# A change to a kernel

A Trainium2 kernel in raw Bass. Each change is traced through the code before it is run; then its result is given, and at the end why.

## The inputs

The reference program's inputs, by name, type and shape:

~~~text
x: float32 [128, 128, 256]
ctx_1024: float32 [128, 128, 256]
L0_xattn_ln1_g: float32 [256]
L0_xattn_ln1_b: float32 [256]
L0_xattn_ln2_g: float32 [256]
L0_xattn_ln2_b: float32 [256]
L0_xattn_ln3_g: float32 [256]
L0_xattn_ln3_b: float32 [256]
L0_xattn_a1_wq: float32 [256, 256]
L0_xattn_a1_wk: float32 [256, 256]
L0_xattn_a1_wv: float32 [256, 256]
L0_xattn_a1_wo: float32 [256, 256]
L0_xattn_a1_bo: float32 [256]
L0_xattn_a2_wq: float32 [256, 256]
L0_xattn_a2_wk: float32 [256, 256]
L0_xattn_a2_wv: float32 [256, 256]
L0_xattn_a2_wo: float32 [256, 256]
L0_xattn_a2_bo: float32 [256]
L0_xattn_ff_w1: float32 [256, 2048]
L0_xattn_ff_b1: float32 [2048]
L0_xattn_ff_w2: float32 [1024, 256]
L0_xattn_ff_b2: float32 [256]
L0_xattn_d_q1: float32 [1]
L0_xattn_d_k1: float32 [1]
L0_xattn_d_v1: float32 [1]
L0_xattn_d_w1: float32 [1]
L0_xattn_d_q2: float32 [1]
L0_xattn_d_k2: float32 [1]
L0_xattn_d_v2: float32 [1]
L0_xattn_d_w2: float32 [1]
~~~

## The kernel

This version passes the check below.

~~~python
from contextlib import ExitStack
import concourse.bass as bass
from concourse import mybir
F32, F32R, BF16, F16 = mybir.dt.float32, mybir.dt.float32r, mybir.dt.bfloat16, mybir.dt.float16
I8, U8, U16, I32 = mybir.dt.int8, mybir.dt.uint8, mybir.dt.uint16, mybir.dt.int32
ALU = mybir.AluOpType
ACT = mybir.ActivationFunctionType
AX = mybir.AxisListType
P = 128
NB, D, H = 128, 256, 16
DH = D // H
C = D // P
GS = 4
TOK = GS * P
NG = NB // GS
FF = 4 * D
FB = FF // P
EPS = 1e-5
SCALE = DH ** -0.5
FP16_1024 = 0x6400
STEPS = 16
LOOP = 10
ACT_SUMS = (1, 1, 2, 1, 1, 1, 0, 1, 0, 1, 0, 1, 0, 1, 1, 1)
JOBS = [
    [("ctxT", 0), ("ctxT", 1), ("down", 2), ("wo2", 2)],
    [("k2", 0), ("down", 3)],
    [("k2", 1), ("wo2", 3), ("v2", 0)],
    [("v2", 1)],
    [("ln2T", 0), ("ln2T", 1), ("q2", 0)],
    [("ln3T", 0), ("ln3T", 1), ("q2", 1), ("wo1", 0)],
    [("gate", 0), ("gate", 1)],
    [("up", 0), ("up", 1), ("ln1T", 0), ("ln1T", 1), ("wo1", 1)],
    [("q1", 0), ("gate", 2), ("gate", 3)],
    [("up", 2), ("up", 3), ("wo1", 2)],
    [("q1", 1), ("gate", 4), ("gate", 5)],
    [("up", 4), ("up", 5), ("wo1", 3)],
    [("k1", 0), ("gate", 6), ("gate", 7)],
    [("up", 6), ("up", 7), ("k1", 1)],
    [("v1", 0), ("down", 0), ("wo2", 0)],
    [("v1", 1), ("down", 1), ("wo2", 1)],
]
FIRST_FULL = 3
def group_of(kind, arg):
    if kind in ("ln1T", "q1", "k1", "v1"):
        return 1
    if kind == "wo1":
        return 0
    if kind in ("ctxT", "k2", "v2", "ln2T", "q2"):
        return -1
    if kind == "wo2":
        return -1 if arg < 2 else -2
    if kind == "down":
        return -2 if arg < 2 else -3
    return -2
class Iteration:
    def __init__(self, i, like):
        self.i, self.like = i, like
        self.jobs = {}
        for step in JOBS:
            for kind, arg in step:
                if 0 <= like + group_of(kind, arg) < NG:
                    self.jobs[kind, arg] = len(self.jobs)
    def has(self, offset):
        return 0 <= self.like + offset < NG
    def step_jobs(self, t):
        return [j for j in JOBS[t] if j in self.jobs]
    def jobs_before(self):
        first = min(self.like, FIRST_FULL)
        before = sum(len(Iteration(k, k).jobs) for k in range(-1, first))
        if self.like <= FIRST_FULL:
            return before
        full = len(Iteration(FIRST_FULL, FIRST_FULL).jobs)
        if self.like < NG - 1:
            return (self.i - FIRST_FULL) * full + before
        return (NG - 1 - FIRST_FULL) * full + before + sum(len(Iteration(k, k).jobs) for k in range(NG - 1, self.like))
    def job(self, kind, arg):
        return self.jobs_before() + self.jobs[kind, arg]
    def bank(self, kind, arg):
        return self.jobs[kind, arg] % 2
    def has_duo(self, t):
        return self.has(0) if t < STEPS // 2 else self.has(-1)
    def duo(self, t):
        if self.like == 0:
            return t
        if self.like == NG:
            return STEPS * (NG - 1) + t
        return self.i * STEPS + (t - STEPS // 2)
    def earlier(self):
        return Iteration(self.i - 1, self.like - 1)
    def ahead(self, t):
        return (self, t) if t < STEPS else (Iteration(self.i + 1, self.like + 1), t - STEPS)
    def back(self, t):
        return (self, t) if t >= 0 else (self.earlier(), t + STEPS)
def build(nc, a, out):
    ctx = ExitStack()
    with ctx:
        def sb(name, shape, dt):
            return ctx.enter_context(nc.sbuf_tensor(name, shape, dt))
        def sem(name):
            return ctx.enter_context(nc.semaphore(name))
        def split(name, shape):
            return sb(name + "_hi", shape, F32R), sb(name + "_lo", shape, F32R)
        W = {k: split(k, [P, C, D]) for k in ("q1", "k1", "v1", "wo1", "q2", "k2", "v2", "wo2")}
        W["w1"] = split("w1", [P, C, 2 * FF])
        W["w2"] = split("w2", [P, FB, D])
        ln_g = sb("ln_g", [P, 3, C], F32)
        ln_b = sb("ln_b", [P, 3, C], F32)
        delta = sb("delta", [P, 8], F32)
        inv_delta = sb("inv_delta", [P, 8], F32)
        row_scale = sb("row_scale", [P, 6, C], F32)
        out_scale = sb("out_scale", [P, 2], F32)
        score_scale = sb("score_scale", [P, 2], F32)
        bias_row = sb("bias_row", [P, 3, D], F32)
        v1_bias = sb("v1_bias", [P, D], F32)
        qk_bias = sb("qk_bias", [P, 3, C], F32)
        ff_bias = sb("ff_bias", [P, 2 * FB], F32)
        half_parity = sb("half_parity", [P, 2], F32)
        ident_f = sb("ident_f", [P, P], F32)
        ident_b = sb("ident_b", [P, P], BF16)
        minus_1024 = sb("minus_1024", [P, P], BF16)
        minus_half = sb("minus_half", [P, GS], F32)
        xin = sb("xin", [P, GS, D], F32)
        xr = sb("xr", [P, GS, D], F32)
        xa = sb("xa", [P, GS, D], F32)
        xb2 = sb("xb2", [P, GS, D], F32)
        x2 = sb("x2", [P, GS, D], F32)
        xb3 = sb("xb3", [P, GS, D], F32)
        bn = sb("bn", [P, 3, GS, 6], F32)
        mv = sb("mv", [P, 3, GS, 2], F32)
        var_eps = sb("var_eps", [P, 3, GS], F32)
        rstd = sb("rstd", [P, 3, GS], F32)
        neg_mean = sb("neg_mean", [P, 3, GS], F32)
        offset = sb("offset", [P, 3, GS], F32)
        hq_hi, hq_lo = split("hq", [P, C, TOK])
        hf_hi, hf_lo = split("hf", [P, C, TOK])
        q8 = sb("q8", [P, 2, 2, TOK], I8)
        v8 = sb("v8", [P, 2, D], I8)
        qb = [sb(f"qb{s}", [P, C, TOK], BF16) for s in (1, 2)]
        km = [sb(f"km{s}", [P, C, 2, TOK], BF16) for s in (1, 2)]
        vp = [sb(f"vp{s}", [P, GS, 2, H // 2, 32], BF16) for s in (1, 2)]
        o_hi = sb("o_hi", [P, 2, C, P], F32R)
        o_lo = sb("o_lo", [P, 2, C, P], F32R)
        gelu = sb("gelu", [P, 4, TOK], F32)
        y_hi, y_lo = split("y", [P, FB, TOK])
        ex = sb("ex", [P, 2, 1024], F32)
        negmax = sb("negmax", [P, 2, 8], F32)
        shift = sb("shift", [P, 2, 8], F32)
        total = sb("total", [P, 2, 8], F32)
        inv_total = sb("inv_total", [P, 2, 8], F32)
        pn = sb("pn", [P, 2, 1024], U8)
        pt = sb("pt", [P, 2, 1024], U16)
        S = ctx.enter_context(nc.psum_tensor("S", [P, 4, 512], F32))
        pT = ctx.enter_context(nc.psum_tensor("pT", [P, 1024], BF16))
        O = ctx.enter_context(nc.psum_tensor("O", [P, 512], F32))
        L = [ctx.enter_context(nc.psum_tensor(f"L{b}", [P, 512], F32)) for b in range(2)]
        par_in = sem("par_in"); w_in = sem("w_in"); const_done = sem("const_done"); const_pool = sem("const_pool")
        par_done = sem("par_done"); w_raw_used = sem("w_raw_used"); w_step = sem("w_step")
        x_in = sem("x_in"); ctx_in = sem("ctx_in"); xr_in = sem("xr_in"); out_done = sem("out_done")
        job_done = sem("job_done")
        emptied = [sem(f"emptied{b}") for b in range(2)]
        scores_done = sem("scores_done"); turned = sem("turned"); pv_done = sem("pv_done")
        max_done = sem("max_done"); shift_done = sem("shift_done"); exp_done = sem("exp_done")
        total_done = sem("total_done"); inv_done = sem("inv_done"); norm_done = sem("norm_done")
        pt_done = sem("pt_done"); o_hi_done = sem("o_hi_done"); o_lo_done = sem("o_lo_done")
        hi_done = {k: sem(f"{k}_hi") for k in ("ctxT", "ln1T", "ln2T", "ln3T")}
        bn_done = [sem(f"bn_done{s}") for s in (1, 2, 3)]
        mv_done = [sem(f"mv_done{s}") for s in (1, 2, 3)]
        eps_done = [sem(f"eps_done{s}") for s in (1, 2, 3)]
        rstd_done = [sem(f"rstd_done{s}") for s in (1, 2, 3)]
        norm_x = [sem(f"norm_x{s}") for s in (1, 2, 3)]
        qk_cast = [sem(f"qk_cast{s}") for s in (1, 2)]
        v_cast = [sem(f"v_cast{s}") for s in (1, 2)]
        xb1_done = sem("xb1_done"); xb2_done = sem("xb2_done")
        xb3_done = sem("xb3_done")
        y_hi_done = sem("y_hi_done"); y_lo_done = sem("y_lo_done")
        pool_waited = sem("pool_waited"); dve_waited = sem("dve_waited"); sp_waited = sem("sp_waited")
        x_v = a["x"].rearrange("(g b) s d -> g s b d", b=GS)
        ctx_v = a["ctx_1024"].rearrange("(g b) s d -> g s b d", b=GS)
        out_v = out.rearrange("(g b) s d -> g s b d", b=GS)
        def of_group(view, g):
            if isinstance(g, int):
                return view[g]
            return view[bass.ds(g, 1)].rearrange("o s b d -> (o s) b d")
        def wait(eng, s, value):
            if not isinstance(value, int) or value > 0:
                eng.wait_ge(s, value)
        def run(eng, body):
            for i in range(-1, FIRST_FULL):
                body(Iteration(i, i))
            with eng.Fori(FIRST_FULL, NG - 1) as i:
                body(Iteration(i, LOOP))
            for i in range(NG - 1, NG + 3):
                body(Iteration(i, i))
        def half_before(it):
            if it.like == LOOP:
                return (it.i - FIRST_FULL) * (len(it.jobs) // 2) + Iteration(FIRST_FULL, FIRST_FULL).jobs_before() // 2
            return it.jobs_before() // 2
        def wait_emptied(eng, it, kind, arg):
            eng.wait_ge(emptied[it.bank(kind, arg)], half_before(it) + it.jobs[kind, arg] // 2 + 1)
        def wait_bank(eng, it, kind, arg):
            wait(eng, emptied[it.bank(kind, arg)], half_before(it) + it.jobs[kind, arg] // 2)
        def wait_all_before(eng, it):
            for b in range(2):
                wait(eng, emptied[b], half_before(it))
        def wait_x2(eng, it):
            wait_emptied(eng, it, "wo2", 3)
            if it.bank("wo2", 2) != it.bank("wo2", 3):
                wait_emptied(eng, it, "wo2", 2)
        def unit(it, t):
            if it.like == 0:
                return t // 2
            if it.like == NG:
                return (STEPS * (NG - 1) + t) // 2
            return it.i * (STEPS // 2) + (t - STEPS // 2) // 2
        def wo_unit(it, kind, s):
            if kind == "wo1":
                return it, 2 * s
            return (it, 8 + 2 * s) if s < 2 else (it.earlier(), 8 + 2 * s)
        def cast_order(kind, arg):
            return {"q1": 0, "k1": 2, "k2": 0, "q2": 2}[kind] + arg
        block = ctx.enter_context(nc.Block())
        stage = ex[:, :, :].rearrange("p r n -> p (r n)")
        w_dram = {
            "q1": "a1_wq", "k1": "a1_wk", "v1": "a1_wv", "wo1": "a1_wo",
            "q2": "a2_wq", "k2": "a2_wk", "v2": "a2_wv", "wo2": "a2_wo",
        }
        PIECES = [["q1", "k1", "v1", "wo1"], ["q2", "k2", "v2", "wo2"], ["w1", 0], ["w1", 1], ["w2"]]
        @block.sync
        def _(sp):
            sp.sem_inc(out_done, 16)
            with nc.allow_non_contiguous_dma(reason="small parameters, once"):
                for s in range(3):
                    sp.dma_start(ln_g[:, s, :], a[f"ln{s + 1}_g"].rearrange("(c p) -> p c", p=P)).then_inc(par_in, 16)
                    sp.dma_start(ln_b[:, s, :], a[f"ln{s + 1}_b"].rearrange("(c p) -> p c", p=P)).then_inc(par_in, 16)
                for n, k in enumerate(("q1", "k1", "v1", "w1", "q2", "k2", "v2", "w2")):
                    sp.dma_start(delta[:, n:n + 1], a[f"d_{k}"].rearrange("(o n) -> o n", o=1).to_broadcast([P, 1])).then_inc(par_in, 16)
                for n, k in enumerate(("a1_bo", "a2_bo", "ff_b2")):
                    sp.dma_start(bias_row[:, n, :], a[k].rearrange("(o n) -> o n", o=1).to_broadcast([P, D])).then_inc(par_in, 16)
                sp.dma_start(ff_bias[:, :], a["ff_b1"].rearrange("(m p) -> p m", p=P)).then_inc(par_in, 16)
            for n, piece in enumerate(PIECES):
                wait(sp, w_step, n)
                if piece[0] == "w1":
                    sp.dma_start(stage, a["ff_w1"][piece[1] * P:(piece[1] + 1) * P, :]).then_inc(w_in, 64)
                elif piece[0] == "w2":
                    sp.dma_start(stage.rearrange("p (f n) -> p f n", f=FB),
                                 a["ff_w2"].rearrange("(f p) n -> p f n", p=P)).then_inc(w_in, 64)
                else:
                    for j, k in enumerate(piece):
                        sp.dma_start(stage[:, j * C * D:(j + 1) * C * D].rearrange("p (c n) -> p c n", c=C),
                                     a[w_dram[k]].rearrange("(c p) n -> p c n", p=P)).then_inc(w_in, 16)
            def store(it, g, s):
                wait_emptied(sp, it, "down", 2 * s)
                sp.sem_inc(sp_waited, 1)
                wait_emptied(sp, it, "down", 2 * s + 1)
                sp.sem_inc(sp_waited, 1)
                sp.dma_start(of_group(out_v, g)[:, 2 * s:2 * s + 2, :], xb3[:, 2 * s:2 * s + 2, :]).then_inc(out_done, 16)
            def body(it):
                i = it.i
                if it.has(1):
                    wait(sp, job_done, it.job("ctxT", 1) + 1 if it.has(-1) else it.jobs_before())
                    sp.sem_inc(sp_waited, 1)
                    sp.dma_start(xin[:, :, :], of_group(x_v, i + 1)).then_inc(x_in, 16)
                if it.has(-3):
                    store(it, i - 3, 1)
                if it.has(0):
                    wait(sp, job_done, it.job("ln1T", 1) + 1 if it.has(1) else it.job("ctxT", 1) + 1)
                    sp.sem_inc(sp_waited, 1)
                    sp.dma_start(xin[:, :, :], of_group(ctx_v, i)).then_inc(ctx_in, 16)
                if it.has(1):
                    if it.has(0):
                        wait_emptied(sp, it, "wo1", 3)
                        sp.sem_inc(sp_waited, 1)
                        wait_emptied(sp, it, "wo1", 2)
                    sp.sem_inc(sp_waited, 1)
                    sp.dma_start(xr[:, :, :], of_group(x_v, i + 1)).then_inc(xr_in, 16)
                if it.has(-2):
                    store(it, i - 2, 0)
            run(sp, body)
            sp.wait_ge(out_done, NG * 2 * 16 + 16)
        @block.tensor
        def _(pe):
            bias_wide = gelu[:, 0, 0:C * P].rearrange("p (c n) -> p c n", c=C)
            pe.wait_ge(par_done, 1)
            for n, piece in enumerate(PIECES):
                pe.wait_ge(w_in, 64 * (n + 1))
                if piece[0] == "q1":
                    for j in range(2):
                        for m in range(C):
                            for c in range(C):
                                pe.matmul(L[0][:, j * C + m:j * C + m + 1],
                                          stage[:, (j * C + c) * D + m * P:(j * C + c) * D + (m + 1) * P],
                                          ln_b[:, 0, c:c + 1], start=c == 0, stop=c == C - 1)
                    for c in range(C):
                        last = pe.matmul(L[1][:, 0:D], bias_wide[:, c, :], stage[:, (2 * C + c) * D:(2 * C + c + 1) * D],
                                         start=c == 0, stop=c == C - 1)
                elif piece[0] == "q2":
                    for m in range(C):
                        for c in range(C):
                            last = pe.matmul(L[0][:, 2 * C + m:2 * C + m + 1], stage[:, c * D + m * P:c * D + (m + 1) * P],
                                             ln_b[:, 1, c:c + 1], start=c == 0, stop=c == C - 1)
                elif piece[0] == "w1":
                    c = piece[1]
                    for m in range(2 * FB):
                        last = pe.matmul(O[:, c * 2 * FB + m:c * 2 * FB + m + 1], stage[:, m * P:(m + 1) * P],
                                         ln_b[:, 2, c:c + 1], start=True, stop=True)
                else:
                    continue
                last.then_inc(w_raw_used, 1)
            pe.wait_ge(w_step, len(PIECES))
            def transposes(it, kind, c, src):
                for s in range(GS):
                    last = pe.transpose(L[it.bank(kind, c)][:, s * P:(s + 1) * P], src[:, s, c * P:(c + 1) * P], ident_f[:, :])
                last.then_inc(job_done, 1)
            def three_passes(dst, w, h, blocks, start_free=True):
                n = 0
                for c in range(blocks):
                    for x, y in ((0, 0), (0, 1), (1, 0)):
                        last = pe.matmul(dst, w(x, c), h(y, c), start=n == 0, stop=n == 3 * blocks - 1)
                        n += 1
                return last
            def feature_job(it, kind, arg, w, m, h):
                three_passes(L[it.bank(kind, arg)][:, :], lambda x, c: W[w][x][:, c, m * P:(m + 1) * P],
                             lambda y, c: h[y][:, c, :], C).then_inc(job_done, 1)
            def token_job(it, kind, arg, w, h, blocks):
                for s in range(2):
                    tok = slice((2 * arg + s) * P, (2 * arg + s + 1) * P)
                    last = three_passes(L[it.bank(kind, arg)][:, s * D:(s + 1) * D], lambda x, c: h[x][:, c, tok],
                                        lambda y, c: W[w][y][:, c, :], blocks)
                last.then_inc(job_done, 1)
            hq, hf, yy = (hq_hi, hq_lo), (hf_hi, hf_lo), (y_hi, y_lo)
            def wait_transposed(it, kind, arg, source):
                for c in range(C):
                    if it.bank(source, c) != it.bank(kind, arg):
                        wait_emptied(pe, it, source, c)
            def job(it, kind, arg):
                i = it.i
                wait_bank(pe, it, kind, arg)
                if kind == "ctxT":
                    pe.wait_ge(ctx_in, (i - 1) * 16 + 16)
                    transposes(it, kind, arg, xin)
                elif kind == "ln1T":
                    pe.wait_ge(norm_x[0], i + 2)
                    transposes(it, kind, arg, xin)
                elif kind == "ln2T":
                    pe.wait_ge(norm_x[1], i)
                    transposes(it, kind, arg, xa)
                elif kind == "ln3T":
                    pe.wait_ge(norm_x[2], i - 1)
                    transposes(it, kind, arg, x2)
                elif kind in ("q1", "k1", "q2", "k2"):
                    wait_transposed(it, kind, arg, {"q1": "ln1T", "k1": "ln1T", "q2": "ln2T", "k2": "ctxT"}[kind])
                    feature_job(it, kind, arg, kind, arg, hq)
                elif kind in ("v1", "v2"):
                    wait_transposed(it, kind, arg, {"v1": "ln1T", "v2": "ctxT"}[kind])
                    token_job(it, kind, arg, kind, hq, C)
                elif kind in ("gate", "up"):
                    wait_transposed(it, kind, arg, "ln3T")
                    feature_job(it, kind, arg, "w1", arg + (FB if kind == "gate" else 0), hf)
                elif kind == "down":
                    g = i + group_of(kind, arg)
                    pe.wait_ge(y_hi_done, (g + 1) * FB)
                    pe.wait_ge(y_lo_done, (g + 1) * FB)
                    tok = slice(arg * P, (arg + 1) * P)
                    three_passes(L[it.bank(kind, arg)][:, 0:D], lambda x, c: yy[x][:, c, tok],
                                 lambda y, c: W["w2"][y][:, c, :], FB).then_inc(job_done, 1)
                else:
                    src, step = wo_unit(it, kind, arg)
                    pe.wait_ge(o_lo_done, unit(src, step) + 1)
                    r = (step // 2) % 2
                    three_passes(L[it.bank(kind, arg)][:, 0:D], lambda x, c: (o_hi, o_lo)[x][:, r, c, :],
                                 lambda y, c: W[kind][y][:, c, :], C).then_inc(job_done, 1)
            def scores(it, t):
                n, att, s, hf_ = it.duo(t), t // 8, t // 2 % GS, t % 2
                wait(pe, exp_done, (n - 1) * 2)
                pe.wait_ge(qk_cast[att], (it.i - att + 1) * 4)
                for q in range(2):
                    p = 2 * hf_ + q
                    rows = slice(32 * p, 32 * p + 32)
                    for c in range(C):
                        last = pe.matmul(S[:, p, c * 256:(c + 1) * 256].rearrange("p (h k) -> p h k", h=2),
                                         qb[att][rows, c, s * P:(s + 1) * P], km[att][rows, c, :, s * P:(s + 1) * P],
                                         start=True, stop=True)
                last.then_inc(scores_done, 1)
            def turn(it, t):
                n, r = it.duo(t), t % 2
                pe.wait_ge(norm_done, n + 1)
                wait(pe, pt_done, n)
                pair = pn[:, r, :].bitcast(BF16)
                for m in range(4):
                    last = pe.transpose(pT[:, m * P:(m + 1) * P], pair[:, m * P:(m + 1) * P], ident_b[:, :])
                last.then_inc(turned, 1)
            def pv(it, t):
                n, att, s, hf_, r = it.duo(t), t // 8, t // 2 % GS, t % 2, t % 2
                if hf_ == 0:
                    wait(pe, o_lo_done, unit(it, t))
                    pe.wait_ge(v_cast[att], (it.i - att + 1) * 2)
                    for c in range(C):
                        for par in range(2):
                            pe.matmul(O[:, c * P:(c + 1) * P], vp[att][:, s, par, 4 * c:4 * c + 4, :].rearrange("p a n -> p (a n)"),
                                      minus_1024[:, :], start=(c, par) == (0, 0), stop=False, skip_group_check=True)
                pe.wait_ge(pt_done, n + 1)
                ptf = pt[:, r, :].bitcast(F16)
                for q in range(2):
                    p = 2 * hf_ + q
                    for c in range(C):
                        for par in range(2):
                            col = par * 512 + (2 * q + c) * P
                            last = pe.matmul(O[32 * p:32 * p + 32, c * P:(c + 1) * P],
                                             vp[att][:, s, par, 4 * c + p, :], ptf[:, col:col + P],
                                             start=False, stop=True, skip_group_check=True)
                last.then_inc(pv_done, 1)
            def body(it):
                for t in range(STEPS):
                    f, ft = it.ahead(t + 1)
                    if f.has_duo(ft):
                        scores(f, ft)
                    b, bt = it.back(t - 2)
                    jobs = it.step_jobs(t)
                    for j in jobs[:1]:
                        job(it, *j)
                    if b.has_duo(bt):
                        turn(b, bt)
                    for j in jobs[1:]:
                        job(it, *j)
                    if b.has_duo(bt):
                        pv(b, bt)
            run(pe, body)
        @block.scalar
        def _(act):
            scale_reg = [act.alloc_register(f"score_scale{s}") for s in (1, 2)]
            act.wait_ge(par_done, 1)
            for s in range(2):
                act.reg_load(scale_reg[s], score_scale[0:1, s:s + 1].bitcast(I32))
            def exps(it, t, q):
                n, r, att = it.duo(t), t % 2, t // 8
                if q == 0:
                    act.wait_ge(shift_done, n + 1)
                    wait(act, norm_done, n - 1)
                for h in range(4 * q, 4 * q + 4):
                    kw = {"accum_out": total[:, r, h:h + 1]} if q >= 2 - ACT_SUMS[t] else {}
                    last = act.activation(ex[:, r, h * P:(h + 1) * P], S[:, 2 * r + q, (h % 4) * P:(h % 4 + 1) * P],
                                          ACT.Exp, bias=shift[:, r, h:h + 1], scale=scale_reg[att], **kw)
                last.then_inc(exp_done, 1)
            def o_out(it, t):
                act.wait_ge(pv_done, it.duo(t) + 1)
                act.activation(o_hi[:, t // 2 % 2, :, :].rearrange("p c n -> p (c n)"), O[:, 0:C * P],
                               ACT.Copy).then_inc(o_hi_done, 1)
            def job(it, kind, arg):
                i, bank = it.i, it.bank(kind, arg)
                if kind in ("ctxT", "ln1T", "ln2T", "ln3T"):
                    act.wait_ge(job_done, it.job(kind, arg) + 1)
                    dst = hf_hi if kind == "ln3T" else hq_hi
                    act.activation(dst[:, arg, :], L[bank][:, :], ACT.Copy).then_inc(hi_done[kind], 1)
                elif kind in ("q1", "k1", "q2", "k2"):
                    st = int(kind[1]) - 1
                    g = i + group_of(kind, arg)
                    k = cast_order(kind, arg)
                    act.wait_ge(job_done, it.job(kind, arg) + 1)
                    wait(act, qk_cast[st], g * 4 + k - 1)
                    col = {"q1": 0, "k1": 1, "q2": 2}.get(kind)
                    bias = 0.0 if col is None else qk_bias[:, col, arg:arg + 1]
                    act.activation(q8[:, st, k % 2, :], L[bank][:, :], ACT.Identity, bias=bias).then_inc(emptied[bank], 1)
                elif kind == "gate":
                    act.wait_ge(job_done, it.job(kind, arg) + 1)
                    wait(act, y_lo_done, (i - 2) * FB + arg - 3)
                    act.activation(gelu[:, arg % 4, :], L[bank][:, :], ACT.Gelu,
                                   bias=ff_bias[:, FB + arg:FB + arg + 1]).then_inc(emptied[bank], 1)
            def ln_norm(st, x, g):
                act.wait_ge(rstd_done[st], g + 1)
                for s in range(GS):
                    last = act.activation(x[:, s, :], x[:, s, :], ACT.Identity, scale=rstd[:, st, s:s + 1],
                                          bias=offset[:, st, s:s + 1])
                last.then_inc(norm_x[st], 1)
            def layer_norms(it, t):
                i = it.i
                if t == 3 and it.has(-1):
                    act.wait_ge(xb2_done, i)
                    ln_norm(1, xa, i - 1)
                if t == 3 and it.has(1):
                    ln_norm(0, xin, i + 1)
                if t == 4 and it.has(-2):
                    act.wait_ge(xb3_done, i - 1)
                    ln_norm(2, x2, i - 2)
            def body(it):
                for t in range(STEPS):
                    jobs = it.step_jobs(t)
                    early = 2 if jobs and jobs[0][0].endswith("T") else 0
                    for q in range(2):
                        if it.has_duo(t):
                            exps(it, t, q)
                        if q == 0:
                            for j in jobs[:early]:
                                job(it, *j)
                    b, bt = it.back(t - 3)
                    if bt % 2 and b.has_duo(bt):
                        o_out(b, bt)
                    for j in jobs[early:]:
                        job(it, *j)
                    layer_norms(it, t)
            run(act, body)
        @block.vector
        def _(dve):
            done = [0]
            def chain(ins):
                ins.then_inc(const_done, 1)
                done[0] += 1
                dve.wait_ge(const_done, done[0])
            chain(dve.memset(half_parity[:, 0:1], 0.0))
            chain(dve.memset(half_parity[:, 1:2], 1.0))
            for p in range(4):
                chain(dve.memset(half_parity[32 * p:32 * p + DH, 0:1], 1.0))
                chain(dve.memset(half_parity[32 * p:32 * p + DH, 1:2], 0.0))
            chain(dve.memset(minus_1024[:, :], -1024.0))
            chain(dve.memset(minus_half[:, :], -0.5))
            for s in range(2):
                chain(dve.memset(vp[s][:, :, :, :, :], 0.0))
            dve.wait_ge(par_in, 16 * 18)
            bias_wide = gelu[:, 0, 0:C * P].rearrange("p (c n) -> p c n", c=C)
            chain(dve.tensor_copy(bias_wide, ln_b[:, 0, :].unsqueeze(2).to_broadcast([P, C, P])))
            chain(dve.reciprocal(inv_delta[:, :], delta[:, :]))
            for n, (stg, d) in enumerate(((0, 0), (0, 1), (0, 2), (1, 4))):
                chain(dve.tensor_scalar(row_scale[:, n, :], ln_g[:, stg, :], inv_delta[:, d:d + 1], None, ALU.mult))
            for n, d in ((4, 5), (5, 6)):
                chain(dve.tensor_copy(row_scale[:, n, :], inv_delta[:, d:d + 1].to_broadcast([P, C])))
            for s in range(2):
                chain(dve.tensor_tensor(out_scale[:, s:s + 1], delta[:, 4 * s + 3:4 * s + 4], delta[:, 4 * s + 2:4 * s + 3], ALU.mult))
                chain(dve.tensor_scalar(score_scale[:, s:s + 1], delta[:, 4 * s:4 * s + 1], delta[:, 4 * s + 1:4 * s + 2], SCALE,
                                        ALU.mult, ALU.mult))
            dve.wait_ge(const_pool, 2)
            dve.tensor_copy(ident_b[:, :], ident_f[:, :]).then_inc(par_done, 1)
            def split_weight(name, src, sel, scale):
                hi, lo = W[name]
                for c, col in scale:
                    last = dve.tensor_scalar(src[:, c], src[:, c], col, None, ALU.mult)
                if scale:
                    chain(last)
                chain(dve.tensor_copy(sel(hi), src))
                return dve.tensor_tensor(sel(lo), src, sel(hi).bitcast(F32), ALU.subtract)
            used = 0
            for n, piece in enumerate(PIECES):
                dve.wait_ge(w_in, 64 * (n + 1))
                if piece[0] != "w2":
                    used += 1
                    dve.wait_ge(w_raw_used, used)
                if n == 0:
                    chain(dve.tensor_scalar(v1_bias[:, :], L[1][:, 0:D], inv_delta[:, 2:3], None, ALU.mult))
                    for j in range(2):
                        chain(dve.tensor_scalar(qk_bias[:, j, :], L[0][:, j * C:(j + 1) * C], inv_delta[:, j:j + 1], None, ALU.mult))
                if n == 1:
                    chain(dve.tensor_scalar(qk_bias[:, 2, :], L[0][:, 2 * C:3 * C], inv_delta[:, 4:5], None, ALU.mult))
                if n == 3:
                    for c in range(C):
                        chain(dve.tensor_tensor(ff_bias[:, :], O[:, c * 2 * FB:(c + 1) * 2 * FB], ff_bias[:, :], ALU.add))
                if piece[0] == "w1":
                    c = piece[1]
                    last = split_weight("w1", stage.rearrange("p (c n) -> p c n", c=1), lambda x: x[:, c:c + 1, :],
                                 [(0, ln_g[:, 2, c:c + 1])])
                elif piece[0] == "w2":
                    last = split_weight("w2", stage.rearrange("p (f n) -> p f n", f=FB), lambda x: x[:, :, :], [])
                else:
                    for j, k in enumerate(piece):
                        src = stage[:, j * C * D:(j + 1) * C * D].rearrange("p (c n) -> p c n", c=C)
                        if k[0] == "w":
                            cols = [(c, out_scale[:, n:n + 1]) for c in range(C)]
                        else:
                            rs = ("q1", "k1", "v1", "q2", "k2", "v2").index(k)
                            cols = [(c, row_scale[:, rs, c:c + 1]) for c in range(C)]
                        last = split_weight(k, src, lambda x: x[:, :, :], cols)
                last.then_inc(w_step, 1)
                dve.wait_ge(w_step, n + 1)
            def heads(ap):
                return ap.rearrange("p (h k) -> p h k", k=P)
            def row_max(it, t):
                n, r = it.duo(t), t % 2
                dve.wait_ge(scores_done, n + 1)
                wait(dve, exp_done, (n - 1) * 2)
                dve.tensor_reduce(negmax[:, r, :], heads(S[:, 2 * r:2 * r + 2, :].rearrange("p a n -> p (a n)")), AX.X, ALU.max,
                                  negate=True).then_inc(max_done, 1)
                dve.wait_ge(max_done, n + 1)
                dve.tensor_scalar(shift[:, r, :], negmax[:, r, :], score_scale[:, t // 8:t // 8 + 1], None,
                                  ALU.mult).then_inc(shift_done, 1)
            def total_count(it, t):
                made = [k for k in range(STEPS) if ACT_SUMS[k] < 2]
                done = len([k for k in made if k <= t])
                half = len([k for k in made if k < STEPS // 2])
                if it.like == 0:
                    return done
                return it.i * len(made) - (len(made) - half) + done - (half if it.like == NG else 0)
            def row_sum(it, t):
                n, r = it.duo(t), t % 2
                dve.wait_ge(exp_done, (n + 1) * 2)
                m = 8 - 4 * ACT_SUMS[t]
                if m:
                    dve.tensor_reduce(total[:, r, 0:m], heads(ex[:, r, 0:m * P]), AX.X, ALU.add).then_inc(total_done, 1)
                    dve.wait_ge(total_done, total_count(it, t))
                wait(dve, norm_done, n - 1)
                dve.reciprocal(inv_total[:, r, :], total[:, r, :]).then_inc(inv_done, 1)
            def unpack(it, t):
                n, r = it.duo(t), t % 2
                dve.wait_ge(turned, n + 1)
                wait(dve, pv_done, n - 1)
                pairs = pT[:, 0:512].bitcast(U16)
                dve.tensor_scalar(pt[:, r, 0:512], pairs, 255, FP16_1024, ALU.bitwise_and, ALU.bitwise_or)
                dve.tensor_scalar(pt[:, r, 512:1024], pairs, 8, FP16_1024, ALU.logical_shift_right,
                                  ALU.bitwise_or).then_inc(pt_done, 1)
            def o_out(it, t):
                r = t // 2 % 2
                dve.wait_ge(o_hi_done, unit(it, t) + 1)
                flat = lambda x: x[:, r, :, :].rearrange("p c n -> p (c n)")
                dve.tensor_tensor(flat(o_lo), O[:, 0:C * P], flat(o_hi).bitcast(F32), ALU.subtract).then_inc(o_lo_done, 1)
            def cast(it, kind, arg):
                st = int(kind[1]) - 1
                k = cast_order(kind, arg)
                wait_emptied(dve, it, kind, arg)
                last_scores(it, st)
                src = q8[:, st, k % 2, :]
                if kind[0] == "q":
                    dve.tensor_copy(qb[st][:, arg, :], src).then_inc(qk_cast[st], 1)
                else:
                    dve.tensor_scalar(km[st][:, arg, 0, :], src, half_parity[:, 0:1], None, ALU.mult)
                    dve.tensor_scalar(km[st][:, arg, 1, :], src, half_parity[:, 1:2], None,
                                      ALU.mult).then_inc(qk_cast[st], 1)
            def job(it, kind, arg):
                i, bank = it.i, it.bank(kind, arg)
                g = i + group_of(kind, arg)
                if kind in ("ctxT", "ln1T", "ln2T", "ln3T"):
                    dve.wait_ge(job_done, it.job(kind, arg) + 1)
                    dve.wait_ge(hi_done[kind], g * C + arg + 1)
                    hi, lo = (hf_hi, hf_lo) if kind == "ln3T" else (hq_hi, hq_lo)
                    dve.tensor_tensor(lo[:, arg, :], L[bank][:, :], hi[:, arg, :].bitcast(F32),
                                      ALU.subtract).then_inc(emptied[bank], 1)
                elif kind in ("v1", "v2"):
                    st = int(kind[1]) - 1
                    dve.wait_ge(job_done, it.job(kind, arg) + 1)
                    wait(dve, v_cast[0], v_casts(it, st, arg, 0))
                    wait(dve, v_cast[1], v_casts(it, st, arg, 1))
                    src = L[bank][:, :].rearrange("p (s n) -> p s n", s=2)
                    if st == 0:
                        dve.tensor_tensor(v8[:, :, :], src, v1_bias[:, :].unsqueeze(1).to_broadcast([P, 2, D]),
                                          ALU.add).then_inc(emptied[bank], 1)
                    else:
                        dve.tensor_copy(v8[:, :, :], src).then_inc(emptied[bank], 1)
                    wait_emptied(dve, it, kind, arg)
                    last_products(it, st)
                    for par in range(2):
                        v_in = v8[:, :, :].rearrange("p s (a h d) -> p s a h d", h=2, d=DH)[:, :, :, par, :]
                        v_out = vp[st][:, 2 * arg:2 * arg + 2, par, :, par * DH:(par + 1) * DH]
                        last = dve.tensor_copy(v_out, v_in)
                    last.then_inc(v_cast[st], 1)
                elif kind == "wo1":
                    dve.wait_ge(job_done, it.job(kind, arg) + 1)
                    dve.wait_ge(xb1_done, g + 1)
                    dve.tensor_tensor(xa[:, arg, :], L[bank][:, 0:D], xr[:, arg, :], ALU.add).then_inc(emptied[bank], 1)
                elif kind == "wo2":
                    dve.wait_ge(job_done, it.job(kind, arg) + 1)
                    dve.wait_ge(xb2_done, g + 1)
                    dve.tensor_tensor(x2[:, arg, :], L[bank][:, 0:D], xb2[:, arg, :], ALU.add).then_inc(emptied[bank], 1)
                elif kind == "up":
                    dve.wait_ge(job_done, it.job(kind, arg) + 1)
                    wait_emptied(dve, it, "gate", arg)
                    y = gelu[:, arg % 4, :]
                    dve.scalar_tensor_tensor(out=y, in0=L[bank][:, :], scalar=ff_bias[:, arg:arg + 1], in1=y, op0=ALU.add,
                                             op1=ALU.mult).then_inc(emptied[bank], 1)
                    wait_emptied(dve, it, kind, arg)
                    dve.tensor_copy(y_hi[:, arg, :], y).then_inc(y_hi_done, 1)
                elif kind == "down":
                    dve.wait_ge(job_done, it.job(kind, arg) + 1)
                    dve.wait_ge(xb3_done, g + 1)
                    dve.tensor_tensor(xb3[:, arg, :], L[bank][:, 0:D], xb3[:, arg, :], ALU.add).then_inc(emptied[bank], 1)
            def v_casts(it, st, arg, other):
                if other == st:
                    return (it.i + (1 if st == 0 else -1)) * 2 + arg
                if st == 0:
                    return it.i * 2 if it.has(-1) else 0
                return (it.i + 1) * 2 if it.has(0) else NG * 2
            def last_scores(it, st):
                if st == 0 and it.has(0):
                    dve.wait_ge(scores_done, it.duo(7) + 1)
                if st == 1 and it.earlier().has(-1):
                    dve.wait_ge(scores_done, it.earlier().duo(15) + 1)
            def last_products(it, st):
                if st == 0 and it.has(0):
                    dve.wait_ge(pv_done, it.duo(7) + 1)
                if st == 1 and it.earlier().has(-1):
                    dve.wait_ge(pv_done, it.earlier().duo(15) + 1)
            def ln_stats(it, st, x, g):
                for s in range(GS):
                    last = dve.bn_stats(bn[:, st, s, :], x[:, s, :])
                last.then_inc(bn_done[st], 1)
                dve.wait_ge(bn_done[st], g + 1)
                dve.sem_inc(dve_waited, 1)
                for s in range(GS):
                    last = dve.bn_aggr(mv[:, st, s, :], bn[:, st, s, :])
                last.then_inc(mv_done[st], 1)
            def late(it, t, kind, arg):
                jobs = it.step_jobs(t)
                n = len(jobs)
                while n > 0 and jobs[n - 1][0] in ("wo1", "wo2", "down") and jobs[n - 1] != ("wo2", 3):
                    n -= 1
                return (kind, arg) in jobs[n:]
            def layer_norms(it, t):
                i = it.i
                if t == 0 and it.has(-1):
                    wait_all_before(dve, it)
                    ln_stats(it, 1, xa, i - 1)
                if t == 2 and it.has(-2):
                    wait_x2(dve, it)
                    ln_stats(it, 2, x2, i - 2)
                if t == 1 and it.has(1):
                    dve.wait_ge(x_in, (i + 2) * 16)
                    ln_stats(it, 0, xin, i + 1)
            def body(it):
                for t in range(STEPS):
                    b1, t1 = it.back(t - 1)
                    b2, t2 = it.back(t - 2)
                    if b1.has_duo(t1):
                        row_sum(b1, t1)
                    for j in b1.step_jobs(t1):
                        if late(b1, t1, *j):
                            job(b1, *j)
                    f, ft = it.ahead(t + 1)
                    if f.has_duo(ft):
                        row_max(f, ft)
                    jobs = [j for j in it.step_jobs(t) if not late(it, t, *j)]
                    turns = 2 if jobs and jobs[0][0].endswith("T") else 0
                    for j in jobs[:turns]:
                        job(it, *j)
                    if b2.has_duo(t2):
                        unpack(b2, t2)
                    b3, t3 = it.back(t - 3)
                    if t3 % 2 and b3.has_duo(t3):
                        o_out(b3, t3)
                    for kind, arg in b1.step_jobs(t1):
                        if kind in ("q1", "k1", "q2", "k2"):
                            cast(b1, kind, arg)
                    for j in jobs[turns:]:
                        job(it, *j)
                    layer_norms(it, t)
            run(dve, body)
        @block.gpsimd
        def _(pool):
            pool.memset(ident_f[:, :], 0.0).then_inc(const_pool, 1)
            pool.wait_ge(const_pool, 1)
            pool.affine_select(out=ident_f[:, :], in_=ident_f[:, :], compare_op=ALU.not_equal, fill=1.0, base=0,
                               pattern=[[-1, P]], channel_multiplier=1).then_inc(const_pool, 1)
            pool.wait_ge(par_done, 1)
            def normalise(it, t):
                n, r, att = it.duo(t), t % 2, t // 8
                pool.wait_ge(inv_done, n + 1)
                wait(pool, turned, n - 1)
                pool.sem_inc(pool_waited, 1)
                view = pn[:, r, :].rearrange("p (m k h) -> p m h k", m=4, h=2)
                for h in range(8):
                    last = pool.tensor_scalar(view[:, h // 2, h % 2, :], ex[:, r, h * P:(h + 1) * P],
                                              inv_total[:, r, h:h + 1], inv_delta[:, 4 * att + 3:4 * att + 4],
                                              ALU.mult, ALU.mult)
                last.then_inc(norm_done, 1)
            def ln_rstd(it, st, g):
                pool.wait_ge(mv_done[st], g + 1)
                wait(pool, norm_x[st], g)
                pool.sem_inc(pool_waited, 1)
                pool.tensor_scalar(neg_mean[:, st, :], mv[:, st, :, 0], -1.0, None, ALU.mult)
                pool.tensor_scalar(var_eps[:, st, :], mv[:, st, :, 1], EPS, None, ALU.add).then_inc(eps_done[st], 1)
                pool.wait_ge(eps_done[st], 2 * g + 1)
                pool.tensor_tensor(rstd[:, st, :], var_eps[:, st, :], minus_half[:, :], ALU.pow).then_inc(eps_done[st], 1)
                pool.wait_ge(eps_done[st], 2 * g + 2)
                pool.tensor_tensor(offset[:, st, :], neg_mean[:, st, :], rstd[:, st, :], ALU.mult).then_inc(rstd_done[st], 1)
            def with_bias(dst, src, n):
                return pool.tensor_tensor(dst[:, :, :], src[:, :, :], bias_row[:, n, :].unsqueeze(1).to_broadcast([P, GS, D]),
                                          ALU.add)
            def body(it):
                i = it.i
                for t in range(STEPS):
                    b1, t1 = it.back(t - 1)
                    if t == 0 and it.has(0):
                        pool.wait_ge(xr_in, (i + 1) * 16)
                        with_bias(xr, xr, 0).then_inc(xb1_done, 1)
                    if b1.has_duo(t1):
                        normalise(b1, t1)
                    if t == 1 and it.has(-1):
                        ln_rstd(it, 1, i - 1)
                    if t == 2 and it.has(1):
                        ln_rstd(it, 0, i + 1)
                    if t == 2 and it.has(-1):
                        if it.has(-2):
                            wait_x2(pool, it)
                        else:
                            wait_all_before(pool, it)
                        with_bias(xb2, xa, 1).then_inc(xb2_done, 1)
                    if t == 3 and it.has(-2):
                        ln_rstd(it, 2, i - 2)
                        wait_x2(pool, it)
                        pool.wait_ge(out_done, (i - 2) * 32 + 16)
                        with_bias(xb3, x2, 2).then_inc(xb3_done, 1)
                    for kind, arg in it.step_jobs(t):
                        if kind == "up":
                            g = i - 2
                            pool.wait_ge(y_hi_done, g * FB + arg + 1)
                            pool.tensor_tensor(y_lo[:, arg, :], gelu[:, arg % 4, :], y_hi[:, arg, :].bitcast(F32),
                                               ALU.subtract).then_inc(y_lo_done, 1)
            run(pool, body)
_INS = ["x", "ctx_1024", "ln1_g", "ln1_b", "ln2_g", "ln2_b", "ln3_g", "ln3_b", "a1_wq", "a1_wk", "a1_wv", "a1_wo", "a1_bo",
        "a2_wq", "a2_wk", "a2_wv", "a2_wo", "a2_bo", "ff_w1", "ff_b1", "ff_w2", "ff_b2",
        "d_q1", "d_k1", "d_v1", "d_w1", "d_q2", "d_k2", "d_v2", "d_w2"]
def kernel(**inputs):
    import numpy as np
    import concourse.bacc as bacc
    from concourse.bass_utils import run_bass_kernel_spmd
    nc = bacc.Bacc("TRN2", target_bir_lowering=False, num_devices=1)
    arrays, aps = {}, {}
    for name in _INS:
        full = name if name in ("x", "ctx_1024") else "L0_xattn_" + name
        arr = np.ascontiguousarray(inputs[full])
        arrays["in_" + name] = arr
        aps[name] = nc.dram_tensor("in_" + name, arr.shape, mybir.dt.from_np(arr.dtype), kind="ExternalInput").ap()
    out = nc.dram_tensor("out", (NB, P, D), F32, kind="ExternalOutput").ap()
    build(nc, aps, out)
    return run_bass_kernel_spmd(nc, [arrays], core_ids=[0]).results[0]["out"]
~~~

## The check

Each version is built for the chip and then run in the instruction-level simulator with its race detector on. The run must end, and the outputs must be finite and agree with the reference within bounds. A version can fail by a data race, a semaphore race, a deadlock, NaN or inf, wrong values, a read of memory that it has not written, or a refusal by the build. The simulator fills memory that was never written with NaN and refuses most reads of bytes that still belong to an earlier tile. The race detector takes semaphore waits and drains, with what follows from them, as order. Queue order serves between TensorE's matmuls and transposes, except in the row-tile case below; on another engine it does not order a compute instruction's write after an earlier compute instruction's read, whatever the distance. It also counts as data races, when nothing orders them, two engines on one PSUM bank and 32-partition quadrant, reads included; two matmuls from different row tiles of one tiling mode into one bank and quadrant; and two Pool instructions in which different Q7 cores both read or both write the same 16 partitions, the cores being counted from each operand's start partition. A wait on an engine's compute instruction covers its earlier compute instructions. Most reads of SBUF or PSUM bytes last written under another tensor's name are refused, padding included.

## Change 1, to the kernel above

~~~diff
--- before.py
+++ after.py
@@ -26,14 +26,14 @@
     [("k2", 0), ("down", 3)],
     [("k2", 1), ("wo2", 3), ("v2", 0)],
     [("v2", 1)],
-    [("ln2T", 0), ("ln2T", 1), ("q2", 0)],
-    [("ln3T", 0), ("ln3T", 1), ("q2", 1), ("wo1", 0)],
+    [("ln2T", 0), ("ln2T", 1), ("wo1", 0)],
+    [("ln3T", 0), ("ln3T", 1), ("q2", 0), ("q2", 1)],
     [("gate", 0), ("gate", 1)],
-    [("up", 0), ("up", 1), ("ln1T", 0), ("ln1T", 1), ("wo1", 1)],
+    [("wo1", 1), ("up", 0), ("up", 1), ("ln1T", 0), ("ln1T", 1)],
     [("q1", 0), ("gate", 2), ("gate", 3)],
-    [("up", 2), ("up", 3), ("wo1", 2)],
+    [("wo1", 2), ("up", 2), ("up", 3)],
     [("q1", 1), ("gate", 4), ("gate", 5)],
-    [("up", 4), ("up", 5), ("wo1", 3)],
+    [("wo1", 3), ("up", 4), ("up", 5)],
     [("k1", 0), ("gate", 6), ("gate", 7)],
     [("up", 6), ("up", 7), ("k1", 1)],
     [("v1", 0), ("down", 0), ("wo2", 0)],
@@ -416,11 +416,12 @@
                         scores(f, ft)
                     b, bt = it.back(t - 2)
                     jobs = it.step_jobs(t)
-                    for j in jobs[:1]:
+                    head = 0 if t % 2 == 0 and jobs and jobs[0][0][:2] == "wo" else 1
+                    for j in jobs[:head]:
                         job(it, *j)
                     if b.has_duo(bt):
                         turn(b, bt)
-                    for j in jobs[1:]:
+                    for j in jobs[head:]:
                         job(it, *j)
                     if b.has_duo(bt):
                         pv(b, bt)
~~~

### Trace

1. The diff, hunk by hunk.
 - `JOBS` step 4: `("q2", 0)` leaves and `("wo1", 0)` enters. Step 5: `wo1 0` leaves and both `q2` jobs follow `ln3T`. This touches `L` banks, `emptied`, `job_done`, `hq`, `q8`, `qb[1]`, `o_hi/o_lo`, `xa`, `xr`.
 - `JOBS` steps 7, 9, 11: `wo1 1/2/3` move from last to first. Same buffers, and the `early`, `turns` and `late` decisions change.
 - Tensor `body`: `head` becomes 0 on an even step whose first job is a `wo` job, so `turn` precedes it.

2. Numbering. A full iteration now reads: `ctxT` 0,1; `down2` 2; `wo2 2` 3; `k2 0` 4; `down3` 5; `k2 1` 6; `wo2 3` 7; `v2` 8,9; `ln2T` 10,11; `wo1 0` 12; `ln3T` 13,14; `q2` 15,16; `gate0/1` 17,18; `wo1 1` 19; `up0/1` 20,21; `ln1T` 22,23; `q1 0` 24; `gate2/3` 25,26; `wo1 2` 27; `up2/3` 28,29; `q1 1` 30; `gate4/5` 31,32; `wo1 3` 33; `up4/5` 34,35; then 36 to 47 as before. The total stays 48. Partial totals are 8 (i=-1), 12 (0), 24 (1), 46 (2), 40 (NG-1), 36 (NG), 24 (NG+1) and 2 (NG+2), all even, so `jobs_before() // 2` stays exact. PE issues in list order, so `job_done` numbers match.

3. Can `emptied` be incremented out of order, since ACT and DVE share it? Job n on PE waits `emptied[bank]` for job n-2 in `wait_bank` before it runs, and the emptying engine waits `job_done` for n. Increments per bank are therefore a chain. Example: 13 (DVE) precedes PE 15, which precedes ACT's increment for 15. No ambiguous wait arises.

4. `wo1 0` at step 4. It waits `o_lo_done >= unit(src, 0) + 1`, made by DVE `o_out(1)` at t=4, after `unpack(2)`, which waits `turned` for duo 2. Full iteration: PE does `ln2T 0`, `turn(2)`, `ln2T 1`, `wo1 0`, `pv(2)`. The turn comes first. DVE's `ln2T 1` depends on PE work that also precedes `wo1 0`. ACT does `exps q0`, both `ln2T`, `exps q1`, `o_out(1)`, and `pv(1)` was issued at t=3. `pv(2)` itself waits the same `o_lo_done` count, so no new cycle forms.

5. Iteration 0: `ln2T` is absent, so step 4 is `[wo1 0]`. With a head of 1, PE would hold `turn(2)` behind `wo1 0`, and DVE would hold `o_out(1)` behind `unpack(2)`. Does this close a cycle? The line `head = 0 if t % 2 == 0 ...` gives 0 here: `turn(2)`, then `wo1 0`. Closed. The only other even step that can start with `wo` is step 2 at i=NG+1 (`[wo2 3]`); there `b.has_duo` is false, so order is moot. Step 14 keeps `v1 0` or `down 0` first wherever `wo2 0` exists.

6. Odd steps use head 1. Step 7: `wo1 1` needs `o_out(3)`, DVE t=6, behind `unpack(4)`, whose `turn(4)` is PE t=6. It does not need `turn(5)`. Steps 9 and 11 need `o_out(5)` and `o_out(7)`, at DVE t=8 and t=10, likewise behind turns of the previous step. Banks at step 7: 19 waits gate0 (17, ACT t=6), 20 waits 18, 21 waits 19, which DVE empties at t=7 after `unpack(5)`; `turn(5)` is issued before 20 and 21. Then 22 waits 20 and 23 waits 21. All progress.

7. DVE order. In step 4 `wo1 0` is trailing, hence late: it runs at t=5 after `row_sum(4)`, before `ln3T`. In steps 7, 9 and 11 with `up` present, `wo1` is not late and runs first at t. These match index order. In iterations 0 and 1, step 7 is `[wo1 1, ln1T 0, ln1T 1]`: `turns` and `early` drop from 2 to 0. PE: `wo1 1`, `turn(5)`, both `ln1T`, `pv(5)`. DVE: `unpack(5)`, `wo1 1`, `ln1T`s. ACT takes `ln1T` after `exps(7)`, whose shift comes from DVE t=6. No circle. Steps 9 and 11 there are `[wo1]` alone, late as before; iteration 0's `wo1 3` (7) waits `wo1 2` (5), emptied at DVE t=10. Fine.

8. `q2` pair. PE t=5: `ln3T 0`, `turn(3)`, `ln3T 1` (14 waits `wo1 0`, 12, emptied at DVE t=5 before `row_max(6)`), 15 waits 13, 16 waits 14. `wait_transposed` covers whichever `ln2T` lies on the other bank. ACT waits `qk_cast[1] >= 4g+1` and `4g+2`, the `k2` casts at t=2 and t=3, so each `q8` slot is free. Both casts now fall at DVE t=6. The first use is `scores(8)` at PE t=7, waiting `qk_cast[1] >= 4i`, all four casts of group i-1; DVE t=6 needs only PE work up to t=6. The order closes.

9. Is `hq` overwritten under `q2`? The next writers are `ln1T`, ACT and DVE, which wait `job_done` for 22 or 23, after 16 on PE. In iteration 1 `q2` is 9,10 and `ln1T` 12,13: same order.

10. `xa`: `wo1 0` now writes `xa[:, 0]` sooner, while `ln2T` of the previous group reads it. The DVE write waits `job_done` for 12, behind 10 and 11. Pool's `with_bias(xb2, xa, 1)` precedes `ln_norm` through `xb2_done`, then `norm_x[1]`, then PE. DVE's `bn_stats` read is carried by `bn_done`, `mv_done`, `rstd_done`. Closed.

11. `o_hi/o_lo` ring: slot s%2 is rewritten by ACT (`o_hi`) and then, behind `o_hi_done`, by DVE (`o_lo`), after `pv_done` of duo 2s+5 (PE t=2s+7). For s=0 the read is PE t=4 against t=7; s=1: 7 against 9; s=2: 9 against 11; s=3: 11 against 13. A completion wait on a later PE matmul covers it; the Trainium skill's TensorE page has matmuls complete in program order.

12. `xr` reload: SP waits 33 then 27, both bank 1, while `wo1 0` sits on bank 0. Does that leave `wo1 0` unordered? All four are DVE instructions, and the wait for 33's increment covers the earlier DVE ones. Before, 29 and 35 were one bank too. In iteration 2 the pair is 25, 31. At NG-1 the banks differ, but `it.has(1)` is false.

13. `gelu`: `up` still waits for `gate arg`, and gate/up order is unchanged, so the `y_lo_done` counts stand. `wait_x2` concerns indices before step 4, unmoved. No new operand, buffer or shape appears.

14. Weighing: no fault was met. The riskiest place is `wo1 0` in iteration 0, saved by `head = 0`; next is the sooner write of `xa`, closed by `dve.wait_ge(job_done, it.job(kind, arg) + 1)`. The forecast is a pass.

Verdict before the run: it passes the check (chance of passing: 93 in 100).

### Result

The version passed the check.

## Why change 1 passed

A near version deadlocked:

~~~text
DeadlockException: Deadlock detected!
simulate(): machine quiescent with 17 timeline(s) still parked — deadlock:
  Core 0: DVE waits for PE, PE waits for DVE.
  The program has branches, so an instruction said to be still to come may never run.
  Core 0: DVE is stuck at I-6390 (EventSemaphore, just before kernel.py:603): turned (Sem115) is 2 and must be >= 3. PE I-445 (Matmult, kernel.py:390) would add 1, but comes 10 instructions after I-434, where PE is stuck; 77 more instructions would add to it.
[cut]
~~~

From that version to this one:

~~~diff
--- before.py
+++ after.py
@@ -417,9 +417,10 @@
                     b, bt = it.back(t - 2)
                     jobs = it.step_jobs(t)
-                    for j in jobs[:1]:
+                    head = 0 if t % 2 == 0 and jobs and jobs[0][0][:2] == "wo" else 1
+                    for j in jobs[:head]:
                         job(it, *j)
                     if b.has_duo(bt):
                         turn(b, bt)
-                    for j in jobs[1:]:
+                    for j in jobs[head:]:
                         job(it, *j)
                     if b.has_duo(bt):
~~~

The tightest place is iteration 0, step 4. `ln2T` needs `has(-1)`, so the list shrinks to `[("wo1", 0)]`.

On PE that job does `pe.wait_ge(o_lo_done, unit(src, step) + 1)`, a count of 1. DVE supplies it in `o_out(1)` at t=4, behind `unpack(2)`, which does `dve.wait_ge(turned, n + 1)`, a count of 3. PE's `turn(2)` supplies that.

With the fixed `jobs[:1]`, `wo1 0` would precede `turn(2)` and close a two-engine cycle. The line `head = 0 if t % 2 == 0 and jobs and jobs[0][0][:2] == "wo" else 1` issues the turn first.

The near version differs only in that head. Its message says `turned` is 2 and must be >= 3, with the adding PE instruction I-445 behind I-434, where PE is stuck. The blocking wait is likely the `o_lo_done` wait of `wo1 0`; the message does not name that semaphore. The rule comes from the code and the message: each queue is in order, so a wait may not precede, on its own queue, the work its producer needs.

Odd steps may keep head 1: `wo1 1` at t=7 needs `o_out(3)` from DVE t=6, which needs no turn later than `turn(4)`, issued at PE t=6.

The trace in hindsight. Step 5 decided it: it named the cycle (PE holding `turn(2)` behind `wo1 0`, DVE holding `o_out(1)` behind `unpack(2)`) and the line that prevents it. The near version's deadlock confirms it. Recounted: the totals 8, 12, 24, 46, 48 and 40, full-iteration indices 0 to 47, the pair 25 and 31 in iteration 2, and the `o_hi` ring times all agree with the code. The pass settles, for the simulator, the odd-step orders of step 6, the later `q2` casts of step 8 and the reuse of `xa` and `o_hi/o_lo` in steps 10 and 11. A run on a chip is not run.

To carry over. When a job list is reordered across engines, recheck the boundary iterations where absent jobs promote another to the head of its step. If that job's wait depends on work issued later on the same queue, the order deadlocks.
